# A change to a kernel

A Trainium2 kernel in raw Bass. Each change is traced through the code before it is run; then its result is given, and at the end why.

## The reference

~~~python
import numpy as np
import jax
import jax.numpy as jnp
def _softmax(x, axis=-1):
    return jax.nn.softmax(x, axis=axis)
def _gelu(x):
    return jax.nn.gelu(x, approximate=True)
def _silu(x):
    return jax.nn.silu(x)
def _sigmoid(x):
    return jax.nn.sigmoid(x)
def _layernorm(x, axis=-1, eps=1e-05):
    m = jnp.mean(x, axis=axis, keepdims=True)
    v = jnp.var(x, axis=axis, keepdims=True)
    return (x - m) / jnp.sqrt(v + eps)
def _scatter_add(tgt, idx, src, axis=0):
    return tgt.at[idx].add(src)
def _segment_sum(src, seg, n):
    return jax.ops.segment_sum(src, seg, n)
kernel_name = 'mk_adj_resnorm_d1_adj_r2_f619af'
def setup_inputs(seed: int=0):
    np.random.seed(seed)
    _w = jnp.asarray
    def _rec_inputs():
        import jax
        import jax.numpy as jnp
        _gk = jax.random.key(seed)
        x = -0.0002928 + 1 * jax.random.normal(jax.random.fold_in(_gk, 1), (8, 1024, 128), jnp.float32)
        _w = (1.0 + jnp.arange(1024, dtype=jnp.float32)) ** (-0.5)
        _w = _w / _w.mean()
        _pij = jnp.clip(0.015625 * _w[:, None] * _w[None, :], 0.0, 1.0)
        _a = jax.random.uniform(jax.random.fold_in(_gk, 2), (8, 1024, 1024)) < _pij
        adj = _a.astype(jnp.int32)
        return (x, adj)
    x, adj = _rec_inputs()
    def _L0_gnn_setup():
        import jax, jax.numpy as jnp
        import numpy as np
        B, N, D_IN, D_OUT, R = (8, 1024, 128, 128, 4)
        key = jax.random.key(seed)
        k1, k2, k3, k4 = jax.random.split(key, 4)
        x = jax.random.normal(k1, (B, N, D_IN), dtype=jnp.float32)
        adj = jnp.zeros((1,), dtype=jnp.float32)
        relation = jax.random.randint(k2, (B, N, N), 0, R + 1, dtype=jnp.int32)
        weight = jax.random.normal(k3, (R, D_IN, D_OUT), dtype=jnp.float32) * 0.05
        bias = jax.random.normal(k4, (D_OUT,), dtype=jnp.float32) * 0.05
        return {'x': x, 'adj': adj, 'relation': relation, 'weight': weight, 'bias': bias}
    _L0_gnn_all = _L0_gnn_setup()
    _L0_gnn_in = {k: v for k, v in _L0_gnn_all.items() if k in ('adj', 'weight', 'bias')}
    del _L0_gnn_all
    return {'x': x, 'adj': adj, 'L0_gnn_adj': _L0_gnn_in['adj'], 'L0_gnn_weight': _L0_gnn_in['weight'], 'L0_gnn_bias': _L0_gnn_in['bias']}
def reference(x, adj, L0_gnn_adj, L0_gnn_weight, L0_gnn_bias):
    import jax
    import jax.numpy as jnp
    def _L0_gnn_ref(x, adj, relation, weight, bias):
        import jax, jax.numpy as jnp
        import numpy as np
        B, N, D_IN, D_OUT, R = (8, 1024, 128, 128, 4)
        rel_ids = jnp.arange(1, weight.shape[0] + 1, dtype=relation.dtype)
        masks = (relation[None] == rel_ids[:, None, None, None]).astype(x.dtype)
        h = jnp.einsum('rbnm,bmd->rbnd', masks, x)
        y = jnp.einsum('rbnd,rdo->bno', h, weight)
        return y + bias
    x = _layernorm(x + _L0_gnn_ref(x, L0_gnn_adj, adj, L0_gnn_weight, L0_gnn_bias), axis=-1)
    return x
_drawn_inputs = setup_inputs
def setup_inputs(seed=0):
    import zlib
    import numpy as np
    out = dict(_drawn_inputs(seed))
    spreads = {}
    factors = {}
    for name, (base, spread) in spreads.items():
        noise = np.random.default_rng([zlib.crc32(name.encode()), seed]).standard_normal(out[name].shape)
        drawn = base * np.exp(spread * noise) if base else spread * noise
        out[name] = jnp.asarray(drawn.astype(out[name].dtype))
    for name, factor in factors.items():
        out[name] = (out[name] * factor).astype(out[name].dtype)
    return out
~~~

## The kernel

This version passes the check below.

~~~python
import concourse.bass as bass
from concourse import mybir
from contextlib import ExitStack
WORD = 4
CH = 4
SET = 60.0
CAP = 2.0
FULL = 2048.5
def relational_layer(nc, x, adj, weight, bias, out):
    fp32, fp32r, bf16 = mybir.dt.float32, mybir.dt.float32r, mybir.dt.bfloat16
    code = mybir.dt.float8e5
    i32, u32, u8 = mybir.dt.int32, mybir.dt.uint32, mybir.dt.uint8
    ALU, ACT, AX = mybir.AluOpType, mybir.ActivationFunctionType, mybir.AxisListType
    B, N, D = x.shape
    R = weight.shape[0]
    P = 128
    TILES = N // P
    J = N // (WORD * P)
    O = TILES // CH
    OP = O * P
    HT = 2 * O
    UNITS = CH * B
    HALVES = 2 * B
    NADJ = 8
    NX = 4
    NMASK = 4
    NMT = 4
    NTOTAL = 3
    NBANK = 3
    NTP = 3
    NY = 2
    BANK = 512
    EPS = 1e-5
    LAST = B - 1
    PARTS = (0, 32, 64)
    x_p = x.rearrange("b (p t) d -> b p (t d)", p=P)
    out_p = out.rearrange("b (p t) d -> b p (t d)", p=P)
    adj_p = adj.rearrange("b (p c o) m -> b c p (o m)", p=P, c=CH)
    ctx = ExitStack()
    with ctx:
        def sb(name, shape, dt):
            return ctx.enter_context(nc.sbuf_tensor(name, shape, dt))
        def pb(name, shape, dt):
            return ctx.enter_context(nc.psum_tensor(name, shape, dt))
        def sem(name):
            return ctx.enter_context(nc.semaphore(name))
        adj_sb = sb("adj_sb", [P, NADJ, O * N], i32)
        mask = sb("mask", [P, NMASK, O * N], u8)
        maskT = sb("maskT", [P, NMT, J, WORD, OP], fp32r)
        counts = sb("counts", [P, UNITS], fp32)
        x_sb = sb("x_sb", [P, NX, TILES, D], fp32)
        x_hi = sb("x_hi", [P, 2, TILES, D], fp32r)
        x_lo = sb("x_lo", [P, 2, TILES, D], fp32r)
        h_sb = sb("h_sb", [P, 2, HT, P], fp32)
        w_sb = sb("w_sb", [P, R, D], fp32)
        bias_rows = sb("bias_rows", [P, D], fp32)
        bias_rest = sb("bias_rest", [P, D], fp32)
        bias_fine = sb("bias_fine", [P, D], fp32)
        bias_parts = sb("bias_parts", [P, D], bf16)
        spread = sb("spread", [P, P], bf16)
        identity = sb("identity", [P, P], fp32)
        ones = sb("ones", [P, P], fp32)
        power = sb("power", [P, TILES], fp32)
        total = sb("total", [P, NTOTAL, TILES, D], fp32)
        stats = sb("stats", [P, 2, TILES, 6], fp32)
        mean_var = sb("mean_var", [P, 2, TILES, 2], fp32)
        var_eps = sb("var_eps", [P, 2, TILES], fp32)
        minus_mean = sb("minus_mean", [P, 2, TILES], fp32)
        scale = sb("scale", [P, 2, TILES], fp32)
        shift = sb("shift", [P, 2, TILES], fp32)
        out_sb = sb("out_sb", [P, B, TILES, D], fp32)
        above = sb("above", [P, 2], fp32)
        warm = sb("warm", [P, BANK], bf16)
        scratch = sb("scratch", [P, R * CH + 2], fp32)
        act_scratch = sb("act_scratch", [P, R * CH + 1], fp32)
        flag = sb("flag", [1, 1], i32)
        h_all = adj_sb[:, CH:CH + 2].rearrange("d n w -> d (n w)").bitcast(fp32).rearrange(
            "d (r t p) -> d r t p", r=R, t=TILES)
        h_ps = pb("h_ps", [P, NBANK, BANK], fp32)
        y_ps = pb("y_ps", [P, NY, HT, D], fp32)
        tp_ps = pb("tp_ps", [P, NTP, BANK], fp32)
        weights_loaded = sem("weights_loaded")
        bias_cleared = sem("bias_cleared")
        bias_loaded = sem("bias_loaded")
        bias_split = sem("bias_split")
        const_set = sem("const_set")
        warm_set = sem("warm_set")
        scratch_set = sem("scratch_set")
        x_loaded = [sem(f"x_loaded{s}") for s in range(NX)]
        adj_loaded = [sem(f"adj_loaded{s}") for s in range(NADJ)]
        masked = sem("masked")
        turned = sem("turned")
        expanded = sem("expanded")
        hi_made = sem("hi_made")
        lo_made = sem("lo_made")
        multiplied = sem("multiplied")
        h_copied = sem("h_copied")
        projected = sem("projected")
        added = sem("added")
        measured = sem("measured")
        aggregated = sem("aggregated")
        var_ready = sem("var_ready")
        negated = sem("negated")
        scaled = sem("scaled")
        shifted = sem("shifted")
        normed = sem("normed")
        act_normed = sem("act_normed")
        stored = sem("stored")
        flag_step = sem("flag_step")
        flag_counted = sem("flag_counted")
        flag_ready = sem("flag_ready")
        g_loaded = sem("g_loaded")
        g_hi_made = sem("g_hi_made")
        g_split = sem("g_split")
        g_masked = sem("g_masked")
        g_turned = sem("g_turned")
        g_expanded = sem("g_expanded")
        g_multiplied = sem("g_multiplied")
        g_h_copied = sem("g_h_copied")
        g_projected = sem("g_projected")
        g_added = sem("g_added")
        g_measured = sem("g_measured")
        g_aggregated = sem("g_aggregated")
        g_var_ready = sem("g_var_ready")
        g_scaled = sem("g_scaled")
        g_normed = sem("g_normed")
        g_stored = sem("g_stored")
        ALL = slice(0, TILES)
        HALF = [slice(0, HT), slice(HT, TILES)]
        QUARTER = [slice(c * O, (c + 1) * O) for c in range(CH)]
        def flat(tiles):
            return tiles.rearrange("p t d -> p (t d)")
        def upper(values):
            return values.bitcast(bf16).rearrange("p (d two) -> p two d", two=2)[:, 1, :]
        def load_adj(eng, b, ch, slot, done):
            eng.dma_start(adj_sb[:, slot], adj_p[b, ch]).then_inc(done, 16)
        def load_x(eng, b, slot, done):
            eng.dma_start(flat(x_sb[:, slot]), x_p[b]).then_inc(done, 16)
        def store(eng, b, place, tiles, done):
            eng.dma_start(out_p[b][:, tiles.start * D:tiles.stop * D], flat(out_sb[:, place, tiles])).then_inc(done, 16)
        def take_lo(eng, x_slot, slot, tiles, done, by):
            eng.tensor_tensor(flat(x_lo[:, slot, tiles]), flat(x_sb[:, x_slot, tiles]),
                              flat(x_hi[:, slot, tiles]).bitcast(fp32), ALU.subtract).then_inc(done, by)
        def turn_words(of, bank, done):
            words = of.bitcast(fp32).rearrange("p (o k j) -> p o j k", o=O, j=J)
            for j in range(J):
                for o in range(O):
                    place = (j * O + o) * P
                    last = nc.tensor.transpose(tp_ps[:, bank, place:place + P], words[:, o, j], identity[:, :])
            last.then_inc(done, 1)
        def turned_codes(bank):
            return tp_ps[:, bank].bitcast(code).rearrange("k (j q e) -> k j e q", j=J, e=WORD)
        def part_products(part, slot, places, bank, first, last_part):
            n = (places.stop - places.start) * OP
            for t in range(TILES):
                last = nc.tensor.matmul(h_ps[:, bank, 0:n], (x_hi, x_lo)[part][:, slot, t, :],
                                        maskT[:, places, t // WORD, t % WORD, :],
                                        start=(first and t == 0), stop=(last_part and t == TILES - 1))
            return last
        def spread_bias(y, tiles, first):
            n = tiles.stop - tiles.start
            return nc.tensor.matmul(y[:, 0:n, :], spread[:, :], bias_parts[:, :].unsqueeze(1).to_broadcast([P, n, D]),
                                    start=first, stop=not first, skip_group_check=True)
        def project(h_of, y, relations, tiles, first):
            for n, s in enumerate(range(tiles.start, tiles.stop)):
                for r in range(relations):
                    last = nc.tensor.matmul(y[:, n, :], h_of(r)[:, s], w_sb[:, r, :], start=(first and r == 0 and n == 0),
                                            stop=(not first and r == relations - 1 and s == tiles.stop - 1),
                                            skip_group_check=True)
            return last
        def measure_rows(slot, place, tiles, done, by):
            for s in range(tiles.start, tiles.stop):
                last = nc.vector.bn_stats(stats[:, slot, s, :], total[:, place, s, :])
            last.then_inc(done, by)
        def aggregate_rows(slot, tiles, done, by):
            for s in range(tiles.start, tiles.stop):
                last = nc.vector.bn_aggr(mean_var[:, slot, s, :], stats[:, slot, s, :])
            last.then_inc(done, by)
        def lift_variance(eng, slot, tiles, done, by):
            eng.tensor_scalar(var_eps[:, slot, tiles], mean_var[:, slot, tiles, 1], EPS, None, ALU.add).then_inc(done, by)
        def row_scales(slot, tiles, done, by):
            nc.gpsimd.tensor_tensor(scale[:, slot, tiles], var_eps[:, slot, tiles], power[:, tiles], ALU.pow).then_inc(done, by)
        def normalize(b, slot, place, tiles, done, by):
            for s in tiles:
                last = nc.vector.tensor_scalar(out_sb[:, b, s, :], total[:, place, s, :], mean_var[:, slot, s, 0:1],
                                               scale[:, slot, s:s + 1], ALU.subtract, ALU.mult)
            last.then_inc(done, by)
        block = ctx.enter_context(nc.Block())
        @block.sync
        def _(sp):
            def load_unit(u):
                if u >= NADJ:
                    sp.wait_ge(masked, u - NADJ + 1)
                load_adj(sp, u // CH, u % CH, u % NADJ, adj_loaded[u % NADJ])
            def load_batch(b):
                if b >= NX:
                    sp.wait_ge(added, CH * (b - NX + 1))
                load_x(sp, b, b % NX, x_loaded[b % NX])
            load_unit(0)
            load_batch(0)
            for u in range(1, UNITS):
                load_unit(u)
                if u % CH == (2 if u >= CH else 3) and u // CH + 1 < B:
                    load_batch(u // CH + 1)
            for b in range(LAST):
                sp.wait_ge(normed, CH * (b + 1))
                sp.wait_ge(act_normed, CH * (b + 1))
                store(sp, b, b, ALL, stored)
            sp.wait_ge(normed, CH * LAST + 2)
            sp.wait_ge(act_normed, CH * LAST + 2)
            store(sp, LAST, LAST, HALF[0], stored)
            for c in range(2):
                sp.wait_ge(normed, CH * LAST + 3 + c)
                sp.wait_ge(act_normed, CH * LAST + 3)
                store(sp, LAST, LAST, QUARTER[2 + c], stored)
            sp.wait_ge(flag_ready, 1)
            again = sp.value_load(flag[0:1, 0:1], min_val=0, max_val=P)
            sp.wait_ge(stored, 16 * (LAST + 3))
            with sp.If(again > 0):
                sp.dma_start(w_sb[:, 1:R, :], weight[1:R].rearrange("r d o -> d r o")).then_inc(weights_loaded, 16)
                sp.sem_inc(g_stored, 16)
                with sp.Fori(0, B) as b:
                    sp.wait_ge(g_stored, 16 * (b + 1))
                    load_x(sp, b, 0, g_loaded)
                    for ch in range(CH):
                        load_adj(sp, b, ch, ch, g_loaded)
                    sp.wait_ge(g_normed, b + 1)
                    store(sp, b, 0, ALL, g_stored)
                sp.wait_ge(g_stored, 16 * (B + 1))
            sp.end_ifs()
        @block.gpsimd
        def _(pool):
            nc.gpsimd.memset(warm[:, :], 0.0).then_inc(warm_set, 1)
            nc.gpsimd.memset(bias_rows[:, :], 0.0).then_inc(bias_cleared, 1)
            nc.gpsimd.memset(ones[:, :], 1.0).then_inc(const_set, 1)
            pool.wait_ge(const_set, 1)
            nc.gpsimd.affine_select(identity[:, :], ones[:, :], [[-1, P]], ALU.is_equal, 0.0, base=0,
                                    channel_multiplier=1).then_inc(const_set, 1)
            nc.gpsimd.memset(power[:, :], -0.5).then_inc(const_set, 1)
            nc.gpsimd.memset(spread[:, :], 1.0).then_inc(const_set, 1)
            nc.gpsimd.memset(bias_parts[:, :], 0.0).then_inc(bias_split, 1)
            def split_bias():
                pool.wait_ge(bias_loaded, 16 * len(PARTS))
                nc.gpsimd.tensor_tensor(bias_rest[:, :], bias_rows[:, :], upper(bias_rows[:, :]),
                                        ALU.subtract).then_inc(bias_split, 1)
                pool.wait_ge(bias_split, 2)
                nc.gpsimd.tensor_tensor(bias_fine[:, :], bias_rest[:, :], upper(bias_rest[:, :]),
                                        ALU.subtract).then_inc(bias_split, 1)
            def hi(b):
                pool.wait_ge(x_loaded[b % NX], 16 * (b // NX + 1))
                if b == 1:
                    pool.wait_ge(lo_made, 2)
                else:
                    pool.wait_ge(multiplied, CH * (b - 1))
                nc.gpsimd.tensor_copy(flat(x_hi[:, b % 2]), flat(x_sb[:, b % NX])).then_inc(hi_made, 1)
            def lo_half(b, half):
                pool.wait_ge(hi_made, b + 1)
                pool.wait_ge(masked, CH * b + 2 * half + 1)
                take_lo(nc.gpsimd, b % NX, b % 2, HALF[half], lo_made, 1)
            def scales(b, tiles, count, by):
                pool.wait_ge(aggregated, count)
                if b >= 2:
                    pool.wait_ge(normed, CH * (b - 1))
                    pool.wait_ge(act_normed, CH * (b - 1))
                lift_variance(nc.gpsimd, b % 2, tiles, var_ready, by)
                nc.gpsimd.tensor_scalar(minus_mean[:, b % 2, tiles], mean_var[:, b % 2, tiles, 0], -1.0, 0.0,
                                        ALU.mult, ALU.add).then_inc(negated, by)
                pool.wait_ge(var_ready, count)
                row_scales(b % 2, tiles, scaled, by)
                pool.wait_ge(scaled, count)
                pool.wait_ge(negated, count)
                nc.gpsimd.tensor_tensor(shift[:, b % 2, tiles], minus_mean[:, b % 2, tiles], scale[:, b % 2, tiles],
                                        ALU.mult).then_inc(shifted, by)
            def scales_half(hf):
                scales(hf // 2, HALF[hf % 2], 2 * (hf + 1), 2)
            split_bias()
            hi(1)
            scales_half(0)
            for b in range(1, B):
                if b + 1 < B:
                    hi(b + 1)
                    lo_half(b + 1, 0)
                scales_half(2 * b - 1)
                if b + 1 < B:
                    lo_half(b + 1, 1)
                scales_half(2 * b)
            scales(LAST, QUARTER[2], 2 * (HALVES - 1) + 1, 1)
            pool.wait_ge(aggregated, 2 * HALVES)
            lift_variance(nc.gpsimd, LAST % 2, QUARTER[3], var_ready, 1)
            pool.wait_ge(var_ready, 2 * HALVES)
            row_scales(LAST % 2, QUARTER[3], scaled, 1)
            pool.wait_ge(flag_ready, 1)
            again = pool.value_load(flag[0:1, 0:1], min_val=0, max_val=P)
            with pool.If(again > 0):
                with pool.Fori(0, B) as b:
                    pool.wait_ge(g_hi_made, b + 1)
                    take_lo(nc.gpsimd, 0, 0, ALL, g_split, 1)
                    pool.wait_ge(g_var_ready, b + 1)
                    row_scales(0, ALL, g_scaled, 1)
            pool.end_ifs()
        @block.scalar
        def _(act):
            def expand(u):
                act.wait_ge(turned, u + 1)
                if u >= NMT:
                    act.wait_ge(multiplied, u - NMT + 1)
                nc.scalar.activation(maskT[:, u % NMT], turned_codes(u % NTP), ACT.Copy,
                                     accum_out=counts[:, u:u + 1]).then_inc(expanded, 1)
            def copy_half(hf):
                act.wait_ge(multiplied, 2 * (hf + 1))
                if hf >= 2:
                    act.wait_ge(projected, 2 * (hf - 1))
                nc.scalar.activation(h_sb[:, hf % 2].rearrange("d t p -> d (t p)"), h_ps[:, hf % NBANK],
                                     ACT.Copy).then_inc(h_copied, 2)
            def copy_quarter(hf, c):
                act.wait_ge(multiplied, 2 * hf + c + 1)
                if hf >= 2:
                    act.wait_ge(projected, 2 * (hf - 1))
                nc.scalar.activation(h_sb[:, hf % 2, QUARTER[c]].rearrange("d t p -> d (t p)"),
                                     h_ps[:, (hf + c) % NBANK, 0:OP], ACT.Copy).then_inc(h_copied, 1)
            def finish(b, tiles, count, by):
                act.wait_ge(shifted, count)
                for s in tiles:
                    last = nc.scalar.activation(out_sb[:, b, s, :], total[:, b % NTOTAL, s, :], ACT.Identity,
                                                bias=shift[:, b % 2, s:s + 1], scale=scale[:, b % 2, s:s + 1])
                last.then_inc(act_normed, by)
            def finish_half(hf):
                finish(hf // 2, range(HT * (hf % 2) + 1, HT * (hf % 2) + HT, O), 2 * (hf + 1), 2)
            act.wait_ge(bias_cleared, 1)
            for q in PARTS:
                act.dma_start(bias_rows[q:q + 1, :], bias.unsqueeze(0)).then_inc(bias_loaded, 16)
            act.dma_start(w_sb[:, 0, :], weight[0]).then_inc(weights_loaded, 16)
            expand(0)
            expand(1)
            copy_quarter(0, 0)
            expand(2)
            copy_quarter(0, 1)
            expand(3)
            expand(4)
            expand(5)
            for hf in range(2, HALVES - 1):
                copy_half(hf - 1)
                expand(2 * hf + 2)
                if hf >= 3:
                    finish_half(hf - 3)
                expand(2 * hf + 3)
            copy_half(HALVES - 2)
            finish_half(HALVES - 4)
            copy_quarter(HALVES - 1, 0)
            finish_half(HALVES - 3)
            copy_quarter(HALVES - 1, 1)
            finish_half(HALVES - 2)
            finish(LAST, (HT + 1,), 2 * (HALVES - 1) + 1, 1)
            act.wait_ge(scratch_set, 1)
            act.wait_ge(flag_ready, 1)
            again = act.value_load(flag[0:1, 0:1], min_val=0, max_val=P)
            with act.If(again > 0):
                with act.Fori(0, B) as b:
                    for r in range(R):
                        for half in range(2):
                            for ch in (2 * half, 2 * half + 1):
                                k = CH * R * b + CH * r + ch
                                act.wait_ge(g_turned, k + 1)
                                if r > 0:
                                    act.wait_ge(g_multiplied, 2 * R * b + 2 * r + half - 1)
                                nc.scalar.copy(act_scratch[:, CH * r + ch + 1:CH * r + ch + 2], act_scratch[:, 0:1])
                                nc.scalar.activation(maskT[:, ch], turned_codes(ch % NTP), ACT.Copy).then_inc(g_expanded, 1)
                            act.wait_ge(g_multiplied, 2 * R * b + 2 * r + half + 1)
                            nc.scalar.copy(h_all[:, r, HALF[half]].rearrange("d t p -> d (t p)"),
                                           h_ps[:, half]).then_inc(g_h_copied, 1)
            act.end_ifs()
        @block.vector
        def _(dve):
            nc.vector.memset(act_scratch[:, :], 0.0).then_inc(scratch_set, 1)
            def convert(u):
                dve.wait_ge(adj_loaded[u % NADJ], 16 * (u // NADJ + 1))
                if u >= NMASK:
                    dve.wait_ge(turned, u - NMASK + 1)
                nc.vector.tensor_scalar(mask[:, u % NMASK], adj_sb[:, u % NADJ].bitcast(u32), CAP, SET,
                                        ALU.min, ALU.mult).then_inc(masked, 1)
            def add(b, y, tiles, count, by):
                dve.wait_ge(projected, count)
                if b >= NTOTAL:
                    dve.wait_ge(act_normed, CH * (b - NTOTAL + 1))
                nc.vector.tensor_tensor(total[:, b % NTOTAL, tiles], y, x_sb[:, b % NX, tiles], ALU.add).then_inc(added, by)
            def measure(b, tiles, count, by):
                dve.wait_ge(added, count)
                measure_rows(b % 2, b % NTOTAL, tiles, measured, by)
            def variances(b, tiles, count, by):
                dve.wait_ge(measured, count)
                aggregate_rows(b % 2, tiles, aggregated, by)
            def finish(b, tiles, count, by):
                dve.wait_ge(scaled, count)
                normalize(b, b % 2, b % NTOTAL, tiles, normed, by)
            def add_half(hf):
                add(hf // 2, y_ps[:, hf % NY], HALF[hf % 2], 2 * (hf + 1), 2)
            def measure_half(hf):
                if hf >= 4:
                    dve.wait_ge(shifted, 2 * (hf - 3))
                measure(hf // 2, HALF[hf % 2], 2 * (hf + 1), 2)
                variances(hf // 2, HALF[hf % 2], 2 * (hf + 1), 2)
            def finish_half(hf):
                finish(hf // 2, range(HT * (hf % 2), HT * (hf % 2) + HT, O), 2 * (hf + 1), 2)
            def add_quarter(c):
                add(LAST, y_ps[:, (1 + c) % NY, 0:O], QUARTER[2 + c], 2 * (HALVES - 1) + c + 1, 1)
            def measure_quarter(c):
                count = 2 * (HALVES - 1) + c + 1
                measure(LAST, QUARTER[2 + c], count, 1)
                variances(LAST, QUARTER[2 + c], count, 1)
            def finish_quarter(c, tiles):
                finish(LAST, tiles, 2 * (HALVES - 1) + c + 1, 1)
            def find_others():
                dve.wait_ge(expanded, UNITS)
                nc.vector.reduce_max(above[:, 0:1], counts[:, :], AX.X).then_inc(flag_step, 1)
                dve.wait_ge(flag_step, 1)
                nc.vector.tensor_scalar(above[:, 1:2], above[:, 0:1], FULL, None, ALU.is_gt).then_inc(flag_step, 1)
            def place_bias():
                dve.wait_ge(bias_split, 3)
                for q, part in zip(PARTS, (bias_rows, bias_rest, bias_fine)):
                    last = nc.vector.tensor_copy(bias_parts[q:q + 1, :], upper(part[q:q + 1, :]))
                last.then_inc(bias_split, 1)
            convert(0)
            dve.wait_ge(x_loaded[0], 16)
            nc.vector.tensor_copy(flat(x_hi[:, 0]), flat(x_sb[:, 0])).then_inc(hi_made, 1)
            dve.wait_ge(hi_made, 1)
            take_lo(nc.vector, 0, 0, ALL, lo_made, 2)
            convert(1)
            convert(2)
            place_bias()
            convert(3)
            dve.wait_ge(hi_made, 2)
            take_lo(nc.vector, 1, 1, ALL, lo_made, 2)
            convert(4)
            for hf in range(1, HALVES - 1):
                for u in (2 * hf + 3, 2 * hf + 4):
                    if u < UNITS:
                        convert(u)
                add_half(hf - 1)
                measure_half(hf - 1)
                if hf >= 2:
                    finish_half(hf - 2)
            find_others()
            add_half(HALVES - 2)
            measure_half(HALVES - 2)
            finish_half(HALVES - 3)
            dve.wait_ge(flag_counted, 1)
            nc.vector.tensor_copy(flag[:, :], tp_ps[0:1, 0, 0:1]).then_inc(flag_ready, 1)
            add_quarter(0)
            measure_quarter(0)
            finish_half(HALVES - 2)
            add_quarter(1)
            measure_quarter(1)
            finish_quarter(0, (HT,))
            finish_quarter(1, (HT + O, HT + O + 1))
            dve.wait_ge(flag_ready, 1)
            again = dve.value_load(flag[0:1, 0:1], min_val=0, max_val=P)
            with dve.If(again > 0):
                with dve.Fori(0, B) as b:
                    dve.wait_ge(g_loaded, 16 * (1 + CH) * (b + 1))
                    nc.vector.memset(scratch[:, 0:1], 0.0)
                    nc.vector.tensor_copy(flat(x_hi[:, 0]), flat(x_sb[:, 0])).then_inc(g_hi_made, 1)
                    for r in range(R):
                        for ch in range(CH):
                            if r > 0:
                                dve.wait_ge(g_turned, CH * R * b + CH * r + ch - CH + 1)
                                nc.vector.memset(scratch[:, CH * r + ch:CH * r + ch + 1], 0.0)
                            nc.vector.tensor_scalar(mask[:, ch], adj_sb[:, ch], float(r + 1), SET, ALU.is_equal,
                                                    ALU.mult).then_inc(g_masked, 1)
                    dve.wait_ge(g_projected, 2 * (b + 1))
                    for half in range(2):
                        last = nc.vector.tensor_tensor(total[:, 0, HALF[half]], y_ps[:, half], x_sb[:, 0, HALF[half]], ALU.add)
                    last.then_inc(g_added, 1)
                    dve.wait_ge(g_added, b + 1)
                    measure_rows(0, 0, ALL, g_measured, 1)
                    dve.wait_ge(g_measured, b + 1)
                    nc.vector.memset(scratch[:, R * CH:R * CH + 1], 0.0)
                    aggregate_rows(0, ALL, g_aggregated, 1)
                    dve.wait_ge(g_aggregated, b + 1)
                    lift_variance(nc.vector, 0, ALL, g_var_ready, 1)
                    dve.wait_ge(g_scaled, b + 1)
                    normalize(0, 0, 0, range(TILES), g_normed, 1)
            dve.end_ifs()
        @block.tensor
        def _(pe):
            def turn(u):
                pe.wait_ge(masked, u + 1)
                if u >= NTP:
                    pe.wait_ge(expanded, u - NTP + 1)
                turn_words(mask[:, u % NMASK], u % NTP, turned)
            def project_half(hf):
                if hf >= NY:
                    pe.wait_ge(added, 2 * (hf - NY + 1))
                pe.wait_ge(h_copied, 2 * (hf + 1))
                project(lambda r: h_sb[:, hf % 2], y_ps[:, hf % NY], 1, HALF[0], True)
                spread_bias(y_ps[:, hf % NY], HALF[0], False).then_inc(projected, 2)
            def project_quarter(hf, c):
                pe.wait_ge(added, 2 * (hf - 1 + c))
                spread_bias(y_ps[:, (1 + c) % NY], QUARTER[0], True)
                pe.wait_ge(h_copied, 2 * hf + c + 1)
                project(lambda r: h_sb[:, hf % 2], y_ps[:, (1 + c) % NY], 1, QUARTER[c], False).then_inc(projected, 1)
            def hi_products(hf):
                b = hf // 2
                place = 2 * hf % NMT
                pe.wait_ge(expanded, 2 * hf + 2)
                pe.wait_ge(hi_made, b + 1)
                if hf >= NBANK:
                    pe.wait_ge(h_copied, 2 * (hf - NBANK + 1))
                part_products(0, b % 2, slice(place, place + 2), hf % NBANK, True, False)
            def lo_products(hf):
                b = hf // 2
                place = 2 * hf % NMT
                pe.wait_ge(lo_made, 2 * (b + 1))
                part_products(1, b % 2, slice(place, place + 2), hf % NBANK, False, True).then_inc(multiplied, 2)
            def hi_quarter(hf, c):
                place = (2 * hf + c) % NMT
                pe.wait_ge(expanded, 2 * hf + c + 1)
                pe.wait_ge(hi_made, hf // 2 + 1)
                part_products(0, hf // 2 % 2, slice(place, place + 1), (hf + c) % NBANK, True, False)
            def lo_quarter(hf, c):
                place = (2 * hf + c) % NMT
                pe.wait_ge(lo_made, 2 * (hf // 2 + 1))
                part_products(1, hf // 2 % 2, slice(place, place + 1), (hf + c) % NBANK, False, True).then_inc(multiplied, 1)
            def keep_warm(times):
                for _ in range(times):
                    nc.tensor.matmul(h_ps[:, NBANK - 1, :], warm[:, 0:P], warm[:, :], start=True, stop=True)
            pe.wait_ge(warm_set, 1)
            keep_warm(12)
            pe.wait_ge(const_set, 4)
            turn(0)
            keep_warm(8)
            hi_quarter(0, 0)
            turn(1)
            lo_quarter(0, 0)
            turn(2)
            hi_quarter(0, 1)
            lo_quarter(0, 1)
            turn(3)
            pe.wait_ge(weights_loaded, 16)
            pe.wait_ge(bias_split, 4)
            project_half(0)
            keep_warm(4)
            hi_products(1)
            turn(4)
            lo_products(1)
            turn(5)
            keep_warm(8)
            for hf in range(2, HALVES - 1):
                hi_products(hf)
                if hf == 2:
                    turn(6)
                project_half(hf - 1)
                turn(2 * hf + 3)
                lo_products(hf)
                if 2 * hf + 4 < UNITS:
                    turn(2 * hf + 4)
            hi_quarter(HALVES - 1, 0)
            project_half(HALVES - 2)
            lo_quarter(HALVES - 1, 0)
            hi_quarter(HALVES - 1, 1)
            pe.wait_ge(flag_step, 2)
            nc.tensor.matmul(tp_ps[0:1, 0, 0:1], above[:, 1:2], ones[:, 0:1], start=True, stop=True).then_inc(flag_counted, 1)
            project_quarter(HALVES - 1, 0)
            lo_quarter(HALVES - 1, 1)
            project_quarter(HALVES - 1, 1)
            pe.wait_ge(flag_ready, 1)
            again = pe.value_load(flag[0:1, 0:1], min_val=0, max_val=P)
            with pe.If(again > 0):
                pe.wait_ge(weights_loaded, 32)
                with pe.Fori(0, B) as b:
                    for r in range(R):
                        for half in range(2):
                            for ch in (2 * half, 2 * half + 1):
                                k = CH * R * b + CH * r + ch
                                pe.wait_ge(g_masked, k + 1)
                                if ch >= NTP:
                                    pe.wait_ge(g_expanded, k - NTP + 1)
                                elif r > 0:
                                    pe.wait_ge(g_expanded, k - ch)
                                turn_words(mask[:, ch], ch % NTP, g_turned)
                            pe.wait_ge(g_split, b + 1)
                            pe.wait_ge(g_expanded, CH * R * b + CH * r + 2 * half + 2)
                            if r > 0:
                                pe.wait_ge(g_h_copied, 2 * R * b + 2 * r + half - 1)
                            part_products(0, 0, slice(2 * half, 2 * half + 2), half, True, False)
                            part_products(1, 0, slice(2 * half, 2 * half + 2), half, False, True).then_inc(g_multiplied, 1)
                    pe.wait_ge(g_h_copied, 2 * R * (b + 1))
                    for half in range(2):
                        spread_bias(y_ps[:, half], HALF[0], True)
                        project(lambda r: h_all[:, r], y_ps[:, half], R, HALF[half], False).then_inc(g_projected, 1)
            pe.end_ifs()
_INS = ['x', 'adj', 'L0_gnn_weight', 'L0_gnn_bias']
def kernel(**inputs):
    import numpy as _np
    import concourse.bacc as _bacc
    from concourse import mybir as _mybir
    from concourse.bass_utils import run_bass_kernel_spmd as _run
    nc = _bacc.Bacc("TRN2", target_bir_lowering=False, num_devices=1)
    arrays, args = {}, []
    for name in _INS:
        a = _np.ascontiguousarray(inputs[name])
        arrays[f"in_{name}_dram"] = a
        args.append(nc.dram_tensor(f"in_{name}_dram", a.shape, _mybir.dt.from_np(a.dtype), kind="ExternalInput").ap())
    x = inputs['x']
    out = nc.dram_tensor("out_0_dram", x.shape, _mybir.dt.from_np(_np.dtype(x.dtype)), kind="ExternalOutput").ap()
    relational_layer(nc, *args, out)
    r = _run(nc, [arrays], core_ids=[0])
    return r.results[0]["out_0_dram"]
~~~

## The check

Each version is built for the chip and then run in the instruction-level simulator with its race detector on. The run must end, and the outputs must be finite and agree with the reference within bounds. A version can fail by a data race, a semaphore race, a deadlock, NaN or inf, wrong values, a read of memory that it has not written, or a refusal by the build. The simulator fills memory that was never written with NaN and refuses most reads of bytes that still belong to an earlier tile.

## Change 1, to the kernel above

~~~diff
--- before.py
+++ after.py
@@ -105,6 +105,9 @@
         shifted = sem("shifted")
         normed = sem("normed")
         act_normed = sem("act_normed")
+        last_lifted = sem("last_lifted")
+        last_negated = sem("last_negated")
+        centred = sem("centred")
         stored = sem("stored")
         flag_step = sem("flag_step")
         flag_counted = sem("flag_counted")
@@ -211,7 +214,7 @@
             store(sp, LAST, LAST, HALF[0], stored)
             for c in range(2):
                 sp.wait_ge(normed, CH * LAST + 3 + c)
-                sp.wait_ge(act_normed, CH * LAST + 3)
+                sp.wait_ge(act_normed, CH * LAST + 3 + c)
                 store(sp, LAST, LAST, QUARTER[2 + c], stored)
             sp.wait_ge(flag_ready, 1)
             again = sp.value_load(flag[0:1, 0:1], min_val=0, max_val=P)
@@ -285,9 +288,7 @@
                     lo_half(b + 1, 1)
                 scales_half(2 * b)
             scales(LAST, QUARTER[2], 2 * (HALVES - 1) + 1, 1)
-            pool.wait_ge(aggregated, 2 * HALVES)
-            lift_variance(nc.gpsimd, LAST % 2, QUARTER[3], var_ready, 1)
-            pool.wait_ge(var_ready, 2 * HALVES)
+            pool.wait_ge(last_lifted, 1)
             row_scales(LAST % 2, QUARTER[3], scaled, 1)
             pool.wait_ge(flag_ready, 1)
             again = pool.value_load(flag[0:1, 0:1], min_val=0, max_val=P)
@@ -324,6 +325,15 @@
                     last = nc.scalar.activation(out_sb[:, b, s, :], total[:, b % NTOTAL, s, :], ACT.Identity,
                                                 bias=shift[:, b % 2, s:s + 1], scale=scale[:, b % 2, s:s + 1])
                 last.then_inc(act_normed, by)
+            def centre_last(s):
+                act.wait_ge(last_negated, 1)
+                nc.scalar.activation(total[:, LAST % NTOTAL, s, :], y_ps[:, 0, s - HT - O, :], ACT.Identity,
+                                     bias=minus_mean[:, LAST % 2, s:s + 1]).then_inc(centred, 1)
+            def scale_last(s):
+                act.wait_ge(centred, 1)
+                act.wait_ge(scaled, 2 * HALVES)
+                nc.scalar.activation(out_sb[:, LAST, s, :], total[:, LAST % NTOTAL, s, :], ACT.Copy,
+                                     scale=scale[:, LAST % 2, s:s + 1]).then_inc(act_normed, 1)
             def finish_half(hf):
                 finish(hf // 2, range(HT * (hf % 2) + 1, HT * (hf % 2) + HT, O), 2 * (hf + 1), 2)
             act.wait_ge(bias_cleared, 1)
@@ -351,6 +361,8 @@
             copy_quarter(HALVES - 1, 1)
             finish_half(HALVES - 2)
             finish(LAST, (HT + 1,), 2 * (HALVES - 1) + 1, 1)
+            centre_last(TILES - 1)
+            scale_last(TILES - 1)
             act.wait_ge(scratch_set, 1)
             act.wait_ge(flag_ready, 1)
             again = act.value_load(flag[0:1, 0:1], min_val=0, max_val=P)
@@ -407,6 +419,20 @@
                 count = 2 * (HALVES - 1) + c + 1
                 measure(LAST, QUARTER[2 + c], count, 1)
                 variances(LAST, QUARTER[2 + c], count, 1)
+            def measure_last():
+                dve.wait_ge(projected, 2 * HALVES)
+                for n, s in enumerate(range(HT + O, TILES)):
+                    last = nc.vector.bn_stats(stats[:, LAST % 2, s, :], y_ps[:, 0, n, :])
+                last.then_inc(measured, 1)
+                variances(LAST, QUARTER[3], 2 * HALVES, 1)
+                dve.wait_ge(aggregated, 2 * HALVES)
+                lift_variance(nc.vector, LAST % 2, QUARTER[3], last_lifted, 1)
+                nc.vector.tensor_scalar(minus_mean[:, LAST % 2, QUARTER[3]], mean_var[:, LAST % 2, QUARTER[3], 0], -1.0, 0.0,
+                                        ALU.mult, ALU.add).then_inc(last_negated, 1)
+            def finish_last(s):
+                dve.wait_ge(scaled, 2 * HALVES)
+                nc.vector.tensor_scalar(out_sb[:, LAST, s, :], y_ps[:, 0, s - HT - O, :], mean_var[:, LAST % 2, s, 0:1],
+                                        scale[:, LAST % 2, s:s + 1], ALU.subtract, ALU.mult).then_inc(normed, 1)
             def finish_quarter(c, tiles):
                 finish(LAST, tiles, 2 * (HALVES - 1) + c + 1, 1)
             def find_others():
@@ -448,10 +474,9 @@
             add_quarter(0)
             measure_quarter(0)
             finish_half(HALVES - 2)
-            add_quarter(1)
-            measure_quarter(1)
+            measure_last()
             finish_quarter(0, (HT,))
-            finish_quarter(1, (HT + O, HT + O + 1))
+            finish_last(HT + O)
             dve.wait_ge(flag_ready, 1)
             again = dve.value_load(flag[0:1, 0:1], min_val=0, max_val=P)
             with dve.If(again > 0):
@@ -493,9 +518,15 @@
                 pe.wait_ge(h_copied, 2 * (hf + 1))
                 project(lambda r: h_sb[:, hf % 2], y_ps[:, hf % NY], 1, HALF[0], True)
                 spread_bias(y_ps[:, hf % NY], HALF[0], False).then_inc(projected, 2)
+            def place_x(b, y, tiles):
+                pe.wait_ge(x_loaded[b % NX], 16 * (b // NX + 1))
+                nc.tensor.matmul(y[:, 0:O, :], identity[:, :], x_sb[:, b % NX, tiles, :], start=False, stop=False,
+                                 skip_group_check=True)
             def project_quarter(hf, c):
                 pe.wait_ge(added, 2 * (hf - 1 + c))
                 spread_bias(y_ps[:, (1 + c) % NY], QUARTER[0], True)
+                if c == 1:
+                    place_x(LAST, y_ps[:, (1 + c) % NY], QUARTER[2 + c])
                 pe.wait_ge(h_copied, 2 * hf + c + 1)
                 project(lambda r: h_sb[:, hf % 2], y_ps[:, (1 + c) % NY], 1, QUARTER[c], False).then_inc(projected, 1)
             def hi_products(hf):
@@ -561,9 +592,9 @@
             nc.tensor.matmul(tp_ps[0:1, 0, 0:1], above[:, 1:2], ones[:, 0:1], start=True, stop=True).then_inc(flag_counted, 1)
             project_quarter(HALVES - 1, 0)
             lo_quarter(HALVES - 1, 1)
-            project_quarter(HALVES - 1, 1)
             pe.wait_ge(flag_ready, 1)
             again = pe.value_load(flag[0:1, 0:1], min_val=0, max_val=P)
+            project_quarter(HALVES - 1, 1)
             with pe.If(again > 0):
                 pe.wait_ge(weights_loaded, 32)
                 with pe.Fori(0, B) as b:
~~~

### Trace

1. The diff, hunk by hunk.
- New semaphores `last_lifted`, `last_negated`, `centred`.
- Sync: the `act_normed` wait before the last two stores becomes `CH * LAST + 3 + c`.
- GpSimd: the `aggregated` wait, `lift_variance` and the `var_ready` wait for `QUARTER[3]` give way to a wait on `last_lifted`.
- Scalar: `centre_last` reads `y_ps[:, 0, 1]` and `minus_mean`, and writes `total[:, 1, 7]`. `scale_last` reads that and `scale`, and writes `out_sb[:, 7, 7]`.
- Scalar: both are called with tile 7.
- Vector: `measure_last` reads `y_ps[:, 0, 0:2]` and writes `stats`, `mean_var`, `var_eps`, `minus_mean`, slot 1, tiles 6 and 7. `finish_last` reads `y_ps[:, 0, 0]` and writes `out_sb[:, 7, 6]`.
- Vector: these replace `add_quarter(1)`, `measure_quarter(1)` and `finish_quarter(1, ...)`.
- Tensor: `place_x` adds a matmul of `identity` with `x_sb[:, 3, 6:8]` into `y_ps[:, 0, 0:2]`.
- Tensor: `project_quarter(HALVES - 1, 1)` moves behind the `flag_ready` wait and `value_load`.

2. Constants. TILES = 8, O = 2, HT = 4, HALVES = 16, LAST = 7, LAST % 2 = 1, LAST % NTOTAL = 1, LAST % NX = 3. `y_ps` is [P, 2, 4, 128] fp32, so one slot holds 4 × 128 × 4 = 2048 bytes per partition. `h_ps` before it takes 3 × 2048 bytes and `tp_ps` another 3 × 2048, 16384 bytes in all. Slot 0 of `y_ps` is therefore one whole bank, and its tiles 0 and 1 share that bank on all 128 partitions.

3. Accumulation in `project_quarter(15, 1)`. `pe.wait_ge(added, 2 * (hf - 1 + c))` is 30, reached by `add_half(14)`, the last earlier reader of slot 14 % 2 = 0. `spread_bias(..., True)` has `start=True` and writes tiles 0:2, 256 columns. `place_x` follows with `start=False` on the same 256 columns. Do the bits let it add? The Trainium skill, "PSUM — Partial Sum Buffer", states that a matmul without the first flag adds where an earlier matmul set the bit, and the bias matmul set exactly those. `project(..., first=False)` then adds the two products. Identity times x is x, both operands are fp32 in SBUF, and the bank ends with bias + x + h·W, the sum that `add_quarter(1)` formed before. `identity` is covered by `pe.wait_ge(const_set, 4)`; `x_loaded[3]` is awaited at 16 × 2 = 32, batches 3 and 7. `then_inc(projected, 1)` stays on the final matmul, giving 32.

4. The moved call. Can `pe.wait_ge(flag_ready, 1)` now hold back something that `flag_ready` needs? Vector raises it after `add_half(14)` (projected ≥ 30), `measure_half(14)`, `finish_half(13)` (scaled ≥ 28) and `flag_counted`. `project_half(14)` and the flag matmul are both issued before the wait on Tensor. `scales_half(13)` on GpSimd needs aggregated ≥ 28 and older `normed` and `act_normed` counts, none of which needs projected = 32. No cycle forms.

5. Semaphore totals.
- `measured`, `aggregated`: 15 halves give 30, quarter 0 gives 31, `measure_last` gives 32, matching the waits at `2 * HALVES`.
- `added` now ends at 31. The highest waits are 31 in `measure_quarter(0)` and 30 on Tensor; Sync waits for at most 16.
- `var_ready` ends at 31, and the wait for 32 went with the removed block.
- `scaled`: 31, then `row_scales` after `last_lifted` gives 32.
- `normed`: 30, 31 from `finish_quarter(0, ...)`, 32 from `finish_last`; Sync waits for 31 and 32.
- `act_normed`: 30, 31 from `finish(LAST, (5,), 31, 1)`, 32 from `scale_last`; Sync now waits for 31 and 32.
Every wait is met, and each new semaphore has a single increment.

6. SBUF writes in `measure_last`. The previous users of slot 1, tiles 6 and 7, belong to batch 5, half 11. Does anything still read `var_eps` or `minus_mean` there when Vector overwrites them? GpSimd read both before `shifted` reached 24. `measure_half(14)` holds `dve.wait_ge(shifted, 22)`, which is short of 24, but `finish_half(13)` waits for scaled ≥ 28, raised by GpSimd two calls later. `finish_half(14)` is a further link: scaled ≥ 30 comes from `scales_half(14)`, which waited for `act_normed` ≥ 24, and Scalar reached that after shifted ≥ 24. The overwrite is ordered. The reads of `mean_var` follow `dve.wait_ge(aggregated, 2 * HALVES)`. `power` and `identity` are unchanged.

7. `total[:, 1, 7]`. The dropped `add_quarter(1)` carried `act_normed` ≥ 20 for batch 4's reads. `add_quarter(0)` has the same wait, and `last_negated` follows it on Vector; tile 7 of batch 4 was read by Scalar itself. `scale_last` reads the tile only after `act.wait_ge(centred, 1)` and scaled ≥ 32. Tile 6 of `total` is no longer written, and no remaining line reads it on the main path. The value (y − mean) × scale is right for both tiles.

8. Readers of bank `y_ps[:, 0]`. In the passing version the single reader was the Vector add. Now there are three.
- `bn_stats` on Vector, after projected ≥ 32.
- `centre_last` on Scalar, columns 128:256, after `act.wait_ge(last_negated, 1)`. That increment follows aggregated ≥ 32, so this read comes after both `bn_stats` and the matmuls.
- `finish_last` on Vector, columns 0:128, after `dve.wait_ge(scaled, 2 * HALVES)`.
Is the Scalar read ordered against `finish_last`? `scaled` = 32 comes from GpSimd, which waited on `last_lifted` from Vector; Scalar is nowhere in that chain. `finish_quarter(0, (HT,))` waits for scaled ≥ 31 only. `centred` is awaited by `scale_last` alone, and no Vector line waits on `act_normed` ≥ 31. In the other direction Scalar does not wait on `normed`. Scalar may reach `centre_last` late, since it first waits for shifted ≥ 31. The two reads are unordered on every schedule.

9. Does it matter that both are reads of disjoint columns? The same page of the Trainium skill reports that any two different engines on one bank and quadrant collide, a ScalarE read against a VectorE read included, whether or not the columns are disjoint, and that the guard has to be by bank. Both reads span 128 partitions, so all four quadrants overlap. This is a PSUM bank conflict.

10. The fallback. `adj` holds only 0 and 1, so the flag stays 0 and the `If` bodies are not run. The stores of quarters 2 and 3 wait for both writers of their tiles.

11. Weighing. Counts, accumulation, first writes and values all close, and no deadlock appears. Whether the builder accepts `ACT.Copy` with a pointer `scale` the Trainium skill does not say; a refusal there would come first but nothing printed shows one. The fault that remains is the unordered pair `centre_last` and `finish_last` on the bank `y_ps[:, 0]`: the missing order is certain, the overlap in time depends on the schedule. The forecast is a failure by a data race, reported as a PSUM bank conflict between Scalar and Vector near the end of the run.

Verdict before the run: it fails with a data race (chance of passing: 24 in 100).

### Result

The version failed with a data race.

~~~text
PsumBankConflict: PSUM bank conflict (core 0): DVE READ(y_ps) and the earlier Activation READ(y_ps) both use PSUM bank 3, partitions 0-31, and nothing orders them: the earlier instruction is Activation instruction #86 and engine DVE is only synchronized with Activation instructions through #82.
Prior Instruction I-657 : ACT Activation wait:S[last_negated]>=1 out=[dt.float32@total_set+1920:[[3072, 128], [1, 128]]] in=[dt.float32@y_ps_set+128:[[1024, 128], [1, 128]], dt.float32@minus_mean_set+15:[[16, 128], [1, 1]], 1, 0] func=ActivationFunctionType.Identity  update:S[centred]++1
Current Instruction I-1188 : DVE TensorScalarPtr wait:S[scaled]>=32 out=[dt.float32@out_sb_set+7936:[[8192, 128], [1, 128]]] in=[dt.float32@y_ps_set:[[1024, 128], [1, 128]], dt.float32@mean_var_set+28:[[32, 128], [1, 1]], dt.float32@scale_set+14:[[16, 128], [1, 1]]] op0=AluOpType.subtract reverse0=False op1=AluOpType.mult reverse1=False apply_transpose=False is_tensor_scalar_addr=False is_scalar_tensor_tensor=False is_tensor_tensor_scan=False negate_second_output=False  update:S[normed]++1
~~~

## Trying a fix

Steps 8 and 9 found it: I-657 is `centre_last`, Activation #86, and I-1188 is `finish_last`, both in bank 3. DVE knows Activation only through #82; `scaled` at 32 adds no order. `finish_last` must also wait for `centred`, which I-657 already raises.

~~~diff
--- before.py
+++ after.py
@@ -431,4 +431,5 @@
                                         ALU.mult, ALU.add).then_inc(last_negated, 1)
             def finish_last(s):
+                dve.wait_ge(centred, 1)
                 dve.wait_ge(scaled, 2 * HALVES)
                 nc.vector.tensor_scalar(out_sb[:, LAST, s, :], y_ps[:, 0, s - HT - O, :], mean_var[:, LAST % 2, s, 0:1],
~~~

The new wait puts the Vector read behind the completed Scalar read; `last_negated` already orders that read after `bn_stats`. The risk is a cycle, but before `centre_last` Scalar needs only `shifted` at 31, `last_negated` and older work, none of it behind `finish_last`. `centred` reaches 1 once, independently of `scaled` at 32, and no count changes. A hidden fault could only lie in the last writes, stores or fallback, whose waits close. Chance of passing: 93 in 100.

The patched version passed the check.

The run confirms that the added wait orders the two reads and closes no cycle; it was not run on a chip. The patch cures the fault. It gives up the overlap of `centre_last` with `finish_last` and keeps the rest of the change. Another place is `centre_last`, with a Scalar wait on `normed` ≥ 32 instead of the added wait: without the added wait, `finish_last` waits on nothing that `centre_last` raises, while the two waits together would close a cycle. No run tested that.

## Why change 1 failed

The Trainium skill, "PSUM — Partial Sum Buffer", gives the rule: two engines may not use one bank and quadrant unordered, even for two reads of disjoint columns. Before the change Vector alone read `y_ps`, and Scalar's `finish` read `total` in SBUF.

A chip would be harmed when the reads overlap: that page reports a collision error and wrong data for the readers (not run on a chip).

The trace in hindsight. Steps 8 and 9 decided it, and they hold: one found the missing order, the other applied the bank rule to two reads. Step 2 holds as well: its layout puts slot 0 of `y_ps` behind the three banks of `h_ps`, which is the bank that the message names.

The doubt in step 11 over `ACT.Copy` with a pointer `scale` is settled for the build: it was accepted, and the patched version passed with it.

To carry over. When a change lets two different engines access one PSUM bank in the same quadrant, trace a semaphore chain from one access to the other; disjoint columns and both being reads do not exempt the pair.
